# A change to a kernel

A Trainium2 kernel in raw Bass for eight cores. Each change is traced through the code before it is run; then its result is given, and at the end why.

## The kernel

This version passes the check below. Parts that the changes do not touch are left out, as marked.

~~~python
from contextlib import ExitStack
import numpy as np
import concourse.bass as bass
from concourse import mybir
F32 = mybir.dt.float32
F32R = mybir.dt.float32r
BF16 = mybir.dt.bfloat16
I32 = mybir.dt.int32
U32 = mybir.dt.uint32
ALU = mybir.AluOpType
ACT = mybir.ActivationFunctionType
AX_X = mybir.AxisListType.X
NCORES = 8
P = 128
NB, T, D = 4, 256, 256
NT, ND = T // P, D // P
H, KV, DH = 16, 4, 16
REP = H // KV
VW = 2 * DH
QC, KC = H * VW, KV * VW
NG = KV
NU = 2 * NG
LAMBDA_INIT = 0.2
EPS = 1e-5
E1, VOCAB = 4, 12500
E2, INNER = 8, 176
SI = 2 * INNER
HID = E2 * INNER + SI
NCH = (HID + P - 1) // P
LAST = HID - (NCH - 1) * P
MASKED = -1.0e30
C_COS, C_SIN = 0, NT * DH
C_IOTA = C_SIN + NT * DH
C_OWN0, C_OWN1 = C_IOTA + E2, C_IOTA + E2 + 1
C_EPS, C_HALF, C_PLUS_HALF = C_OWN1 + 1, C_OWN1 + 2, C_OWN1 + 3
C_SIGN = C_PLUS_HALF + 1
NCONST = C_SIGN + 2
S_GNW, S_GNB, S_LAM, NSMALL = 0, NG, 2 * NG, 2 * NG + 4 * DH
QA = REP * VW
QB = QC - QA
HGROUPS = [(11, 3), (0, 4), (4, 4), (8, 3)]
NSPLIT = len(HGROUPS) - 1
def build(nc, a, out):
    ctx = ExitStack()
    with ctx:
        def sb(name, shape, dt=F32):
            return ctx.enter_context(nc.sbuf_tensor(name, shape, dt))
        def sem(name):
            return ctx.enter_context(nc.semaphore(name))
# ... lines 50 to 52 left out
        with ExitStack() as raw:
            sgu, gu, dn = (raw.enter_context(nc.sbuf_tensor(name, shape, F32)) for name, shape in shapes)
        sgu_lo, gu_lo, dn_lo = (sb(name + "_lo", shape, F32R) for name, shape in shapes)
        sgu_hi = sb("sgu_hi", shapes[0][1], F32R)
        bias_in, bias = sb("bias_in", [3, 2, 2 * SI]), sb("bias", [1, D])
        const = sb("const", [P, NCONST])
        small = sb("small", [P, NSMALL])
        ident, blk = sb("ident", [P, P]), sb("blk", [P, P])
        ident_r = sb("ident_r", [P, P], F32R)
# ... lines 62 to 74 left out
        own_part = sb("own_part", [P, NG, NT, P])
        own = sb("own", [P, NG, P])
        y = sb("y", [P, NG, P])
        gstat, gmv = sb("gstat", [P, NG, 6]), sb("gmv", [P, NG, 2])
        gtmp = sb("gtmp", [P, 4, NG])
        x_own = sb("x_own", [P, D + 1])
        tok = sb("tok", [P, P], I32)
        reached, routed, half_routed = sb("reached", [P, E1 - 1, P]), sb("routed", [P, E1, P]), sb("half_routed", [P, E1, P])
        xb = sb("xb", [P, 2, D + 1])
# ... lines 84 to 95 left out
        with ExitStack() as lead_in:
            def sb_l(name, shape, dt=F32):
                return lead_in.enter_context(nc.sbuf_tensor(name, shape, dt))
            x_in, xt, wqkv = sb_l("x_in", [P, NT, D]), sb_l("xt", [P, ND, T]), sb_l("wqkv", [P, ND * (QC + 2 * KC)])
            w_at = tuple(ND * n for n in (0, KC, KC + QA, KC + QC, QC + 2 * KC))
            w_k, w_qa, w_qb, w_v = (wqkv[:, a0:a1].rearrange("p (c n) -> p c n", c=ND) for a0, a1 in zip(w_at, w_at[1:]))
            table, rope, qk = sb_l("table", [P, 2, NT, KC]), sb_l("rope", [P, 2, NT, QC + KC]), sb_l("qk", [P, NT, QC + KC])
        gu_hi = sb("gu_hi", shapes[1][1], F32R)
        with ExitStack() as attention:
            def sb_a(name, shape, dt=F32):
                return attention.enter_context(nc.sbuf_tensor(name, shape, dt))
            sums_t, inv_t = sb_a("sums_t", [P, 2 * T]), sb_a("inv_t", [P, 2 * T])
            parts_n = sb_a("parts_n", [P, 2, T])
            qt, kt = sb_a("qt", [P, H, T], F32R), sb_a("kt", [P, 2, KV, T], F32R)
            stack_q = sb_a("stack_q", [P, NT, H, 2, 4, DH], F32R)
            stack_k = sb_a("stack_k", [P, NT, KV, 2, 4, DH], F32R)
            probs_0, probs_1 = sb_a("probs_0", [P, 2, REP, 2, T]), sb_a("probs_1", [P, 2, REP, 2, P])
            v, v_second = sb_a("v", [P, NT, KC]), sb_a("v_second", [P, NT, KC])
        n_whole = HGROUPS[NSPLIT][1]
        dn_hi = sb("dn_hi", [P, NCH - n_whole, D], F32R)
        gate_t, gate_a, hid = sb("gate_t", [P, HID]), sb("gate_a", [P, HID]), sb("hid", [P, HID])
        ht, ht_whole = sb("ht", [P, 2, NCH - n_whole, P], F32R), sb("ht_whole", [P, n_whole, P])
        xm = gate_t[:, 0:ND * E1 * P].rearrange("p (c e t) -> p c e t", c=ND, e=E1)
        hm = gate_a[:, 0:ND * E1 * P].rearrange("p (c e t) -> p c e t", c=ND, e=E1)
        z_tanh, zh = (hid[:, k * D:(k + 1) * D] for k in range(2))
        bank = ctx.enter_context(nc.psum_tensor("bank", [P, 8, 512], F32))
        s_x, s_const, s_wk, s_wq, s_wv, s_small, s_own, s_tok = (
            sem("s_" + n) for n in ("x", "const", "wk", "wq", "wv", "small", "own", "tok"))
        s_wo, s_ctx, s_sgu, s_gu, s_dn, s_bias, s_out = (
            sem("s_" + n) for n in ("wo", "ctx", "sgu", "gu", "dn", "bias", "out"))
        f_ready, i_zero, i_ready, blk_ready, z_ready, c_ready = (
            sem(n) for n in ("f_ready", "i_zero", "i_ready", "blk_ready", "z_ready", "c_ready"))
        lam_sum, lam_exp, lam_ready, gn_ready = (sem(n) for n in ("lam_sum", "lam_exp", "lam_ready", "gn_ready"))
        a_aggr, a_var, a_rstd, a_xc, a_xt_mm, a_xt0, a_xt1 = (
            sem("a_" + n) for n in ("aggr", "var", "rstd", "xc", "xt_mm", "xt0", "xt1"))
        a_table, a_proj, a_v_mm, a_v, a_mul, a_rot, a_rot_b, a_hi, a_lo = (
            sem("a_" + n) for n in ("table", "proj", "v_mm", "v", "mul", "rot", "rot_b", "hi", "lo"))
        a_tk, a_kt0, a_kt1, a_qt1 = (sem("a_" + n) for n in ("tk", "kt0", "kt1", "qt1"))
        a_s, a_max, a_hi_m, a_shift = sem("a_s"), sem("a_max"), sem("a_hi_m"), sem("a_shift")
        a_tr, a_taken, a_kept = sem("a_tr"), sem("a_taken"), sem("a_kept")
        a_sum, a_pv, a_pv_read, a_inv = (
            sem("a_" + n) for n in ("sum", "pv", "pv_read", "inv"))
        a_ao, a_ao_last = sem("a_ao"), sem("a_ao_last")
        t_reached, t_routed = sem("t_reached"), sem("t_routed")
        (g_part, g_half, g_own, g_agg, g_off, g_dev, g_mm, g_eps, g_var, g_cen, g_y, g_y_last,
         g_wo, g_mean) = (
            sem("g_" + n) for n in ("part", "half", "own", "agg", "off", "dev", "mm", "eps", "var", "cen",
                                    "y", "y_last", "wo", "mean"))
        b_x, b_aggr, b_var, b_rstd, b_std, b_xc, b_tr, b_xm, b_xt, b_z, b_act, b_h, b_htr, b_hm, b_y = (
            sem("b_" + n) for n in ("x", "aggr", "var", "rstd", "std", "xc", "tr", "xm", "xt", "z", "act", "h", "htr", "hm",
                                    "y"))
        b_str, b_row, b_up, b_neg, b_re, b_tanh, b_hid, b_ctr, b_ct, b_down, b_out = (
            sem("b_" + n) for n in ("str", "row", "up", "neg", "re", "tanh", "hid", "ctr", "ct", "down", "out"))
        w_hi, w_lo, b_xl, b_cl, b_route, b_shared, b_bias_hi, b_bias, w_sum, w_mean, w_mean_ct = (
            sem(n) for n in ("w_hi", "w_lo", "b_xl", "b_cl", "b_route", "b_shared", "b_bias_hi", "b_bias", "w_sum", "w_mean", "w_mean_ct"))
        dve_done, pool_done = sem("dve_done"), sem("pool_done")
        S_RING, B_RING, SUM_BANK, O_BANK = (0, 1, 2), (3, 4, 5), 6, 7
        inv = bank[:, SUM_BANK, 0:2 * NU]
        XT_BANK, K_BANK, QA_BANK, QB_BANK, V_BANK, KT_BANK = (0, 1), 2, 3, (6, 7), 6, (1, 2)
        DEV_BANK, G_BANK, WO_BANK, WARM_BANK = (0, 4), (1, 3), 0, 2
        XM_BANK, Z_BANK, HM_BANK, Y_BANK, XN_BANK, STD_BANK = (4, 7), (5, 6), (4, 7), 3, (5, 0), 1
        SG_BANK, SU_BANK, EX_BANK, HT_BANK, DN_BANK = 5, 4, (6, 0, 1, 2, 4, 5, 6, 0), (3, 1, 2, 3), 7
        RT_BANK = 3
        top_e, gap, share, weight, first = (bank[:, RT_BANK, 384 + 8 * k:384 + 8 * (k + 1)] for k in range(5))
        ROUTER, SHARED_UP = slice(0, E2), slice(E2, E2 + SI)
        def columns(n):
            return slice(E2 * INNER, HID) if n == 0 else slice((n - 1) * INNER, n * INNER)
        S_USES = 6
        def score_bank(g, i):
            return bank[:, S_RING[(S_USES * g + i) % len(S_RING)], :]
        TR_0, S_00, TR_1, S_01, S_11, QUERY = 0, 1, 3, 4, 6, 8
        FIRST_USES = {TR_0: 2, S_00: 4, S_00 + 1: 5}
        QUERY_USES = ((0, 1), (3, 6))
        QUERIES_DVE = (1, 6, 13, 23)
        def ring_use(g, i):
            if g == 0 and i in FIRST_USES:
                return FIRST_USES[i]
            return 4 + 10 * min(g, 2) + 8 * max(g - 2, 0) + i
        def query_use(g, t):
            return QUERY_USES[g][t] if g < 2 else ring_use(g - 2, QUERY + t)
        def ring_bank(k):
            return bank[:, B_RING[k % len(B_RING)], :]
        def taken(k):
            if k in QUERIES_DVE:
                return a_qt1, QUERIES_DVE.index(k) + 1
            return a_taken, k + 1 - sum(q < k for q in QUERIES_DVE)
        BLOCKS = ((S_00, 0, 0), (S_01, 0, 1), (S_11, 1, 1))
        def prob(g, s, t, l):
            if s == 1:
                return probs_1[:, g % 2, :, l, :]
            return probs_0[:, g % 2, :, l, t * P:(t + 1) * P]
        def parts(j, t):
            if j == 0:
                dst, src, places = stack_k[:, t, :, :, :, :], qk[:, t, QC:], (slice(0, 2), 2)
            else:
                hs, cols = (slice(0, REP), slice(0, QA)) if j == 1 else (slice(REP, H), slice(QA, QC))
                dst, src, places = stack_q[:, t, hs, :, :, :], qk[:, t, cols], (slice(0, 4, 2), 1)
            dst = dst.rearrange("p g l v d -> p (g l) v d")
            return src.rearrange("p (m d) -> p m d", d=DH), dst[:, :, places[0], :], dst[:, :, places[1], :]
        W_SHARED, W_EXPERT, W_DOWN = 0, ND, ND + E2
        def piece(i):
            if i < W_EXPERT:
                return sgu[:, i, :], sgu_hi[:, i, :], sgu_lo[:, i, :]
            if i < W_DOWN:
                e = i - W_EXPERT
                return gu[:, e, :, :], gu_hi[:, e, :, :], gu_lo[:, e, :, :]
            c0, n = HGROUPS[i - W_DOWN]
            o = slice(at(i - W_DOWN), at(i - W_DOWN) + n)
            return dn[:, c0:c0 + n, :], dn_hi[:, o, :], dn_lo[:, c0:c0 + n, :]
        def at(j):
            return sum(n for _, n in HGROUPS[:j])
        def low_piece(engine, i):
            w, hi, lo = piece(i)
            return engine.tensor_tensor(lo, w, hi.bitcast(F32), ALU.subtract)
        HALVES = (slice(0, NG - 1), slice(NG - 1, NG))
        ON_POOL = NG - 2
        def summed_halves(g):
            return (a_ao, g + 1) if g < ON_POOL else (a_ao_last, g - ON_POOL + 1)
        block = ctx.enter_context(nc.Block())
        @block.sync
        def _(sp):
            sp.dma_start(x_in[:, :, :], a["x"]).then_inc(s_x, 16)
            sp.dma_start(const[:, :], a["consts"]).then_inc(s_const, 16)
            sp.dma_start(wqkv[:, w_at[2]:w_at[3]], a["wqkv"][:, w_at[2]:w_at[3]]).then_inc(s_wq, 16)
            sp.dma_start(wqkv[:, w_at[3]:], a["wqkv"][:, w_at[3]:]).then_inc(s_wv, 16)
            sp.dma_start(x_own[:, 0:D], a["x_own"]).then_inc(s_own, 16)
            sp.dma_start(tok[:, :], a["tok"]).then_inc(s_tok, 16)
            sp.dma_start(wo[:, :, 0:D], a["wo"]).then_inc(s_wo, 16)
            sp.dma_start(sgu[:, :, :], a["sgu"]).then_inc(s_sgu, 16)
            sp.dma_start(bias_in[:, :, :], a["bias_in"]).then_inc(s_bias, 16)
            sp.dma_start(bias[:, :], a["bias"]).then_inc(s_bias, 16)
            sp.dma_start(ct[:, :, :, 0:D], a["ctx"]).then_inc(s_ctx, 16)
            for e in range(0, E2, 2):
                sp.dma_start(gu[:, e:e + 2, :, :], a["gu"][:, e:e + 2, :, :]).then_inc(s_gu, 16)
            rows = a["dn"][0:(NCH - 1) * P, :].rearrange("(c p) d -> p c d", p=P)
            sp.dma_start(dn[:, 0:NCH - 1, :], rows).then_inc(s_dn, 16)
            sp.dma_start(dn[0:LAST, NCH - 1, :], a["dn"][(NCH - 1) * P:, :]).then_inc(s_dn, 16)
            sp.wait_ge(b_out, 1)
            sp.dma_start(out, result[:, :]).then_inc(s_out, 16)
            sp.wait_ge(s_out, 16)
        @block.gpsimd
        def _(pool):
            eps, minus_half = const[:, C_EPS:C_EPS + 1], const[:, C_HALF:C_HALF + 1]
            pool.memset(ident[:, :], 0.0).then_inc(i_zero, 1)
            pool.wait_ge(i_zero, 1)
# ... lines 241 to 249 left out
            ins.then_inc(z_ready, 1)
            pool.wait_ge(s_const, 16)
            pool.wait_ge(a_aggr, NT)
            pool.tensor_tensor(var_a[:, :], mv_a[:, :, 1], eps.to_broadcast([P, NT]), ALU.add).then_inc(a_var, 1)
# ... lines 254 to 257 left out
            for k, c0 in enumerate((C_COS, C_SIN)):
                pool.tensor_tensor(
                    table[:, k, :, :].rearrange("p t (m d) -> p t m d", d=DH),
                    const[:, c0:c0 + NT * DH].rearrange("p (t d) -> p t d", t=NT).unsqueeze(2).to_broadcast(
                        [P, NT, KC // DH, DH]),
                    rstd_a[:, :].unsqueeze(2).unsqueeze(3).to_broadcast([P, NT, KC // DH, DH]), ALU.mult
                    ).then_inc(a_table, 1)
            for l in range(2):
                pool.memset(kt[:, l, :, :].bitcast(F32), 0.0).then_inc(z_ready, 1)
            pool.wait_ge(s_small, 16)
            pool.tensor_scalar(gn[:, :, :], small[:, 0:2 * NG].rearrange("p (k g) -> p k g", k=2),
                               1.0 - LAMBDA_INIT, None, ALU.mult).then_inc(gn_ready, 1)
            pool.wait_ge(blk_ready, 1)
            pool.tensor_tensor(centre[:, :], ident[:, :], blk[:, :], ALU.subtract).then_inc(gn_ready, 1)
            def routes():
                pool.wait_ge(s_tok, 16)
                for e in range(1, E1):
                    pool.tensor_scalar(reached[:, e - 1, :], tok[:, :], float(e * (VOCAB // E1)), None, ALU.is_ge
                                       ).then_inc(t_reached, 1)
                pool.tensor_scalar(routed[:, E1 - 1, :], tok[:, :], float((E1 - 1) * (VOCAB // E1)), None, ALU.is_ge
                                   ).then_inc(t_reached, 1)
                pool.tensor_scalar(routed[:, 0, :], tok[:, :], float(VOCAB // E1), None, ALU.is_lt).then_inc(t_reached, 1)
                pool.wait_ge(t_reached, E1 + 1)
                pool.tensor_tensor(routed[:, 1:E1 - 1, :], reached[:, 0:E1 - 2, :], reached[:, 1:, :], ALU.subtract
                                   ).then_inc(t_routed, 1)
                pool.wait_ge(t_routed, 1)
                pool.tensor_tensor(half_routed[:, :, :].rearrange("p e t -> p (e t)"), routed[:, :, :].rearrange("p e t -> p (e t)"),
                                   const[:, C_PLUS_HALF:C_PLUS_HALF + 1].to_broadcast([P, E1 * P]), ALU.mult
                                   ).then_inc(t_routed, 1)
            routes()
            for t in range(NT):
                pool.wait_ge(a_mul, t + 1)
                pool.tensor_tensor(qk[:, t, QA:QC], rope[:, 0, t, QA:QC], rope[:, 1, t, QA:QC], ALU.add
                                   ).then_inc(a_rot_b, 1)
            def shift(g, t):
                pool.wait_ge(a_max, S_USES * g + (2 if t == 0 else S_USES))
                heads = slice(REP * g, REP * (g + 1))
                high, rest = (stack_q[:, t, heads, :, 3, k] for k in range(2))
                pool.tensor_scalar(high, nmax[:, g % 2, t, :, :], 1.0, None, ALU.mult).then_inc(a_hi_m, 1)
                pool.wait_ge(a_hi_m, NT * g + t + 1)
                pool.tensor_tensor(rest, nmax[:, g % 2, t, :, :], high.bitcast(F32), ALU.subtract).then_inc(a_shift, 1)
            def attended(g):
                pool.wait_ge(a_pv_read, g + 1)
                pool.tensor_tensor(ao[:, g, :], parts_n[:, 0, :], parts_n[:, 1, :], ALU.add).then_inc(a_ao, 1)
            def own_tokens(g):
                pool.wait_ge(*summed_halves(g))
                for t, col in ((0, C_OWN0), (1, C_OWN1)):
                    pool.tensor_tensor(own_part[:, g, t, :], ao[:, g, t * P:(t + 1) * P],
                                       const[:, col:col + 1].to_broadcast([P, P]), ALU.mult).then_inc(g_part, 1)
                pool.wait_ge(g_part, 2 * g + 2)
                pool.tensor_tensor(own[:, g, :], own_part[:, g, 0, :], own_part[:, g, 1, :], ALU.add).then_inc(g_own, 1)
            def low(i):
                pool.wait_ge(w_hi, i + 1)
                low_piece(pool, i).then_inc(w_lo, 1)
            def past(g, i):
                first, s, t = BLOCKS[i]
                for l in range(2):
                    pool.wait_ge(*taken(ring_use(g, first + l)))
                    block = prob(g, s, t, l)
                    pool.affine_select(block, block, [[0, REP], [1, P]], ALU.is_ge, 0.0, base=0, channel_multiplier=-1
                                       ).then_inc(a_kept, 1)
            shift(0, 0)
            shift(0, 1)
            for g in range(NG):
# ... lines 322 to 324 left out
                if g == 0:
                    pool.wait_ge(a_v, 1)
                    pool.wait_ge(lam_ready, 1)
                    pool.tensor_tensor(v_second[:, :, :].rearrange("p t c -> p (t c)"),
                                       v[:, :, :].rearrange("p t c -> p (t c)"),
                                       lam[:, 5:6].to_broadcast([P, NT * KC]), ALU.mult).then_inc(a_v, 1)
                for i in ((0,), (1,), (2,), ())[g]:
                    low(i)
# ... lines 333 to 351 left out
            for k in range(2):
# ... lines 353 to 357 left out
                if k == 1:
                    pool.tensor_tensor(std[:, :], var_b[:, k:k + 1], rstd_b[:, k:k + 1], ALU.mult).then_inc(b_std, 1)
                    pool.wait_ge(b_std, 1)
                    pool.tensor_tensor(std_parts[:, 0:2], std[:, :].to_broadcast([P, 2]), const[:, C_SIGN:C_SIGN + 2],
                                       ALU.mult).then_inc(b_std, 1)
                    pool.wait_ge(b_std, 2)
                    pool.tensor_tensor(std_parts[:, 2:3], std[:, :], std_parts[:, 0:1].bitcast(F32), ALU.subtract
                                       ).then_inc(b_std, 1)
                pool.tensor_scalar(half_b[:, k:k + 1], rstd_b[:, k:k + 1], 0.5, None, ALU.mult).then_inc(pool_done, 1)
                pool.wait_ge(pool_done, 2 * k + 1)
                pool.tensor_tensor(half_sq[:, k:k + 1], half_b[:, k:k + 1], rstd_b[:, k:k + 1], ALU.mult
                                   ).then_inc(pool_done, 1)
                if k == 1:
                    pool.wait_ge(pool_done, 2 * k + 2)
                    pool.tensor_scalar(quarter_sq[:, :], half_sq[:, 1:2], 0.5, None, ALU.mult).then_inc(pool_done, 1)
                for i in (range(6, W_DOWN), range(W_DOWN, W_DOWN + NSPLIT))[k]:
                    low(i)
        @block.scalar
        def _(act):
            act.dma_start(wqkv[:, 0:w_at[2]], a["wqkv"][:, 0:w_at[2]]).then_inc(s_wk, 16)
            act.dma_start(small[:, :], a["small"]).then_inc(s_small, 16)
            act.preload_act_table(ACT.Exp)
            act.wait_ge(a_xt_mm, 1)
            act.activation(xt[:, :, 0:P], bank[:, XT_BANK[0], 0:D].rearrange("p (c t) -> p c t", c=ND), ACT.Copy
                           ).then_inc(a_xt0, 1)
            act.wait_ge(lam_sum, 1)
            act.activation(lam[:, 2:4], lam[:, 0:2], ACT.Exp).then_inc(lam_exp, 1)
            def high(j):
                act.wait_ge(a_rot if j < 2 else a_rot_b, j % 2 + 1)
                for t in range(NT) if j < 2 else (j - 2,):
                    src, hi, lo = parts(min(j, 2), t)
                    n = src.shape[1]
                    ins = act.activation(hi, src.unsqueeze(2).to_broadcast([P, n, 2, DH]), ACT.Copy)
                ins.then_inc(a_hi, 1)
            def keys(t):
                act.wait_ge(a_tk, t + 1)
                act.wait_ge(z_ready, 3)
                for l in range(t, 2):
                    r = slice(64 * l, 64 * l + 64)
                    ins = act.activation(kt[r, l, :, t * P:(t + 1) * P],
                                         bank[r, KT_BANK[t], :].rearrange("p (g s) -> p g s", g=KV), ACT.Copy)
                ins.then_inc(a_kt0, 1)
            def queries(g, k):
                act.wait_ge(a_tr, k + 1)
                act.activation(qt[:, REP * g:REP * (g + 1), 0:P], ring_bank(k).rearrange("p (h s) -> p h s", h=REP), ACT.Copy
                               ).then_inc(a_taken, 1)
            def values():
                act.wait_ge(a_v_mm, 1)
                act.wait_ge(a_rstd, 1)
                for t in range(NT):
                    ins = act.activation(v[:, t, :], bank[:, V_BANK, t * KC:(t + 1) * KC], ACT.Copy,
                                         scale=rstd_a[:, t:t + 1])
                ins.then_inc(a_v, 1)
            def shifted(g, t):
                k = ring_use(g, (TR_0, TR_1)[t])
                act.wait_ge(a_tr, k + 1)
                act.activation(qt[:, REP * g:REP * (g + 1), t * P:(t + 1) * P],
                               ring_bank(k).rearrange("p (h s) -> p h s", h=REP), ACT.Copy).then_inc(a_taken, 1)
            def exps(g, i):
                first, s, t = BLOCKS[i]
                if g >= 2:
                    act.wait_ge(a_pv, g - 1)
                for l in range(2):
                    k = ring_use(g, first + l)
                    act.wait_ge(a_tr, k + 1)
                    act.activation(prob(g, s, t, l), ring_bank(k).rearrange("p (h s) -> p h s", h=REP), ACT.Exp,
                                   scale=DH ** -0.5).then_inc(a_taken, 1)
            def high_piece(i):
                w, hi, _ = piece(i)
                act.activation(hi, w, ACT.Copy).then_inc(w_hi, 1)
# ... lines 428 to 454 left out
            def row_means(rows, at, n, sums):
                act.wait_ge(w_sum, sums)
                return act.activation(rows, row_sum[:, at:at + n].rearrange("p (a n) -> p a n", a=rows.shape[1]), ACT.Copy,
                                      scale=1.0 / D)
# ... lines 459 to 473 left out
            for g in range(NG - 1):
                act.wait_ge(g_var, 1)
                act.wait_ge(g_cen, g + 1)
                act.activation(y[:, g, :], own[:, g, :], ACT.Identity, scale=gtmp[:, 3, g:g + 1],
                               bias=gn[:, 1, g:g + 1]).then_inc(g_y, 1)
            def residual(k, b):
                act.wait_ge(b_xc, ND * (k + 1))
                act.activation(xb[:, k, :], bank[:, b, 0:D + 1], ACT.Copy).then_inc(b_x, 1)
# ... lines 482 to 506 left out
            def gate(n):
                src = bank[:, SG_BANK, 0:SI] if n == 0 else bank[:, EX_BANK[n - 1], 0:INNER]
                act.wait_ge(b_up, max(n + 1, 2))
                act.activation(gate_t[:, columns(n)], src, ACT.Tanh, scale=half_b[:, 1:2]).then_inc(b_tanh, 1)
# ... lines 511 to 535 left out
        def _(dve):
            steps, turn = [0], [0]
            def mark(ins):
                ins.then_inc(dve_done, 1)
                steps[0] += 1
            def settle():
                dve.wait_ge(dve_done, steps[0])
            def apart():
                k = turn[0] = (turn[0] + 1) % 64
                dve.tensor_copy(passed[:, k:k + 1], one_col)
            one_col = filler[:, 0:1]
            dve.memset(filler[:, :], 1.0).then_inc(f_ready, 1)
            mark(dve.memset(one[:, :], 1.0))
            dve.memset(ones[:, :], 1.0).then_inc(f_ready, 1)
            mark(dve.memset(blk[:, :], 0.0))
            settle()
            for k in range(P // VW):
                rows = slice(k * VW, (k + 1) * VW)
                ins = dve.memset(blk[rows, rows], 1.0 / VW)
            ins.then_inc(blk_ready, 1)
            mark(dve.memset(dn[LAST:, NCH - 1, :], 0.0))
            dve.wait_ge(s_x, 16)
            before = steps[0]
            for t in range(NT):
                mark(dve.bn_stats(stat_a[:, t, :], x_in[:, t, :]))
            for t in range(NT):
                dve.wait_ge(dve_done, before + t + 1)
                dve.bn_aggr(mv_a[:, t, :], stat_a[:, t, :]).then_inc(a_aggr, 1)
            for t in range(NT):
                dve.wait_ge(a_aggr, t + 1)
                dve.tensor_scalar(x_in[:, t, :], x_in[:, t, :], mv_a[:, t, 0:1], None, ALU.subtract).then_inc(a_xc, 1)
            dve.wait_ge(i_ready, 1)
            dve.tensor_copy(ident_r[:, :], ident[:, :])
            dve.tensor_copy(ident_b[:, :], ident[:, :]).then_inc(c_ready, 1)
            dve.wait_ge(a_xt_mm, 2)
            dve.tensor_copy(xt[:, :, P:], bank[:, XT_BANK[1], 0:D].rearrange("p (c t) -> p c t", c=ND)
                            ).then_inc(a_xt1, 1)
            lams = small[:, S_LAM:].rearrange("p (k d) -> p k d", d=DH)
            dve.wait_ge(s_small, 16)
            for k in range(2):
                mark(dve.tensor_tensor(lams[:, 2 * k, :], lams[:, 2 * k, :], lams[:, 2 * k + 1, :], ALU.mult))
            settle()
            dve.tensor_reduce(lam[:, 0:2], lams[:, 0:4:2, :], AX_X, ALU.add).then_inc(lam_sum, 1)
            def rotate(j, which=range(2)):
                dve.wait_ge(a_proj, j + 1)
                if j < 2:
                    src = bank[:, K_BANK if j == 0 else QA_BANK, 0:NT * P].rearrange("p (t c) -> p t c", t=NT)
                    cols = slice(QC, QC + KC) if j == 0 else slice(0, QA)
                    products = [rope[:, k, :, cols] for k in range(2)]
                    factors = [table[:, k, :, :] for k in range(2)]
                else:
                    src = bank[:, QB_BANK[j - 2], 0:QB].rearrange("p (r c) -> p r c", c=KC)
                    products = [rope[:, k, j - 2, QA:].rearrange("p (r c) -> p r c", c=KC)[:, 0:QB // KC, :] for k in range(2)]
                    factors = [table[:, k, j - 2, :].unsqueeze(1).to_broadcast([P, QB // KC, KC]) for k in range(2)]
                dve.wait_ge(a_table, 2)
                if 0 in which:
# ... lines 592 to 597 left out
                if j < 2:
                    mark(sin)
                    settle()
                    dve.tensor_tensor(qk[:, :, cols], rope[:, 0, :, cols], rope[:, 1, :, cols], ALU.add
                                      ).then_inc(a_rot, 1)
                else:
                    sin.then_inc(a_mul, 1)
            def low(j):
                dve.wait_ge(a_hi, j + 1)
                for t in range(NT) if j < 2 else (j - 2,):
                    src, hi, lo = parts(min(j, 2), t)
                    ins = dve.tensor_tensor(lo, src, hi[:, :, 0, :].bitcast(F32), ALU.subtract)
                ins.then_inc(a_lo, 1)
            def keys():
                dve.wait_ge(a_tk, 2)
                dve.wait_ge(z_ready, 3)
                dve.tensor_copy(kt[0:64, 0, :, P:], bank[0:64, KT_BANK[1], :].rearrange("p (g s) -> p g s", g=KV)
                                ).then_inc(a_kt1, 1)
            def queries(g):
                k = query_use(g, 1)
                dve.wait_ge(a_tr, k + 1)
                dve.tensor_copy(qt[:, REP * g:REP * (g + 1), P:], ring_bank(k).rearrange("p (h s) -> p h s", h=REP)
                                ).then_inc(a_qt1, 1)
            def maxima(g, i):
                dve.wait_ge(a_s, S_USES * g + i + 1)
                if i < 2:
                    out = nmax[:, g % 2, 0, 2 * i:2 * i + 2, :].rearrange("p h l -> p (h l)")
                else:
                    out = nmax[:, g % 2, 1, i - 2, :]
                n = out.shape[1]
                dve.tensor_reduce(out, score_bank(g, i).rearrange("p (m s) -> p m s", m=n), AX_X, ALU.max, negate=True
                                  ).then_inc(a_max, 1)
            def invert(g):
                dve.wait_ge(a_sum, g + 1)
                mark(dve.transpose(sums_t[:, :], bank[:, SUM_BANK, :]))
                settle()
                mark(dve.reciprocal(inv, sums_t[:, 0:2 * T:VW]))
                settle()
                dve.transpose(inv_t[:, :].rearrange("p (b r) -> p b r", r=VW),
                              inv.unsqueeze(2).to_broadcast([P, 2 * NU, VW])).then_inc(a_inv, 1)
            def normalise(g):
                dve.wait_ge(a_inv, g + 1)
                dve.wait_ge(a_pv, g + 1)
                if g > 0:
                    dve.wait_ge(*summed_halves(g - 1))
                dve.tensor_tensor(parts_n[:, :, :].rearrange("p l t -> p (l t)"), bank[:, O_BANK, :], inv_t[:, :], ALU.mult
                                  ).then_inc(a_pv_read, 1)
            def add_halves(g):
                dve.wait_ge(a_pv_read, g + 1)
                dve.tensor_tensor(ao[:, g, :], parts_n[:, 0, :], parts_n[:, 1, :], ALU.add).then_inc(a_ao_last, 1)
            def row_sums(loaded, rows, at, n, first=0):
                dve.wait_ge(loaded, 16)
                dve.tensor_reduce(row_sum[:, at:at + n], rows[:, first:first + n, 0:D], AX_X, ALU.add).then_inc(w_sum, 1)
            def group_stats(g):
                dve.wait_ge(*summed_halves(g))
                mark(dve.bn_stats(gstat[:, g, :], ao[:, g, :]))
            def group_aggr(g):
                settle()
                apart()
                dve.bn_aggr(gmv[:, g, :], gstat[:, g, :]).then_inc(g_agg, 1)
            def group_means(k, gs):
                dve.wait_ge(g_off, k + 1)
                dev = bank[:, DEV_BANK[k], gs]
                dve.tensor_scalar(gtmp[:, 1, gs], dev, dev, None, ALU.mult).then_inc(g_dev, 1)
            def group_vars(k, gs):
                dve.wait_ge(g_mm, k + 1)
                dve.tensor_scalar(gtmp[:, 2, gs], bank[:, G_BANK[k], 0:2 * NG].rearrange("p (g s) -> p g s", s=2)[:, gs, 1],
                                  EPS, None, ALU.add).then_inc(g_eps, 1)
                mark(dve.tensor_copy(gtmp[:, 0, gs], bank[:, G_BANK[k], 0:2 * NG].rearrange("p (g s) -> p g s", s=2)[:, gs, 0]))
            def centred(g):
                dve.tensor_scalar(own[:, g, :], own[:, g, :], gtmp[:, 0, g:g + 1], gn[:, 0, g:g + 1], ALU.subtract,
                                  ALU.mult).then_inc(g_cen, 1)
# ... lines 670 to 738 left out
            def norm(k):
                src = bank[:, (WO_BANK, Y_BANK)[k], :]
                for c in range(ND):
                    cols = slice(c * P, (c + 1) * P)
                    dve.tensor_scalar(xc[:, k, cols], src[:, cols], src[:, D:D + 1], None, ALU.subtract).then_inc(b_xc, 1)
            def norm_stats(k):
                dve.wait_ge(b_xc, ND * (k + 1))
                mark(dve.bn_stats(stat_b[:, k, :], xc[:, k, :]))
            def variance(k):
                dve.bn_aggr(mv_b[:, k, :], stat_b[:, k, :]).then_inc(b_aggr, 1)
            FIRST_HALF, SECOND_HALF = slice(0, E1 // 2), slice(E1 // 2, E1)
            def masked(dst, src, mask, done, halves=(FIRST_HALF, SECOND_HALF)):
                for es in halves:
                    dve.tensor_tensor(dst[:, es, :], src.unsqueeze(1).to_broadcast([P, E1 // 2, P]), mask[:, es, :],
                                      ALU.mult).then_inc(done, 1)
# ... lines 754 to 778 left out
            norm_stats(1)
            settle()
            apart()
            variance(1)
# ... lines 783 to 787 left out
            def gated(n):
                src = bank[:, SG_BANK, 0:SI] if n == 0 else bank[:, EX_BANK[n - 1], 0:INNER]
                dve.wait_ge(b_tanh, n + 1)
                mark(dve.scalar_tensor_tensor(gate_a[:, columns(n)], gate_t[:, columns(n)], 1.0, src, ALU.add, ALU.mult))
                done.append(steps[0])
            def hidden(n):
                up = bank[:, SU_BANK, SHARED_UP] if n == 0 else bank[:, EX_BANK[n - 1], INNER:2 * INNER]
                dve.wait_ge(dve_done, done[n])
                if n == 0:
                    dve.wait_ge(b_shared, 1)
                dve.scalar_tensor_tensor(hid[:, columns(n)], gate_a[:, columns(n)],
                                         half_sq[:, 1:2] if n == 0 else comb[:, n - 1:n], up, ALU.mult, ALU.mult
                                         ).then_inc(b_hid, 1)
            def low_hidden(j):
                c0, n = HGROUPS[j]
                dve.wait_ge(b_ct, j + 1)
                whole = n - (c0 + n == NCH)
                src = bank[:, HT_BANK[j], 0:n * P].rearrange("p (c t) -> p c t", c=n)
                hi, lo = (ht[:, k, at(j):at(j) + n, :] for k in range(2))
                ins = dve.tensor_tensor(lo[:, 0:whole, :], src[:, 0:whole, :], hi[:, 0:whole, :].bitcast(F32),
                                        ALU.subtract)
                if whole < n:
                    ins = dve.tensor_tensor(lo[0:LAST, whole, :], src[0:LAST, whole, :],
                                            hi[0:LAST, whole, :].bitcast(F32), ALU.subtract)
                ins.then_inc(b_cl, 1)
            dve.wait_ge(b_route, 1)
            dve.wait_ge(b_x, 2)
            mark(dve.max(top[:, :], bank[:, SU_BANK, ROUTER]))
            settle()
            apart()
            mark(dve.max_index(top_i[:, :], top[:, :], bank[:, SU_BANK, ROUTER]))
            mark(dve.tensor_scalar(gap[:, 0:1], top[:, 0:1], top[:, 1:2], None, ALU.subtract))
            settle()
            mark(dve.tensor_copy(top_e, top_i[:, :]))
            dve.tensor_scalar(gap[:, 1:2], top[:, 1:2], top[:, 0:1], None, ALU.subtract).then_inc(b_neg, 1)
            dve.wait_ge(b_re, 1)
            dve.wait_ge(pool_done, 5)
            mark(dve.tensor_scalar(weight[:, 0:2], share[:, 0:2], 1.0, quarter_sq[:, :], ALU.add, ALU.mult))
            settle()
            apart()
            iota = const[:, C_IOTA:C_IOTA + E2]
            mark(dve.tensor_scalar(first, iota, top_e[:, 0:1], weight[:, 0:1], ALU.is_equal, ALU.mult))
            mark(dve.tensor_scalar(second[:, :], iota, top_e[:, 1:2], weight[:, 1:2], ALU.is_equal, ALU.mult))
            settle()
            mark(dve.tensor_tensor(comb[:, :], first, second[:, :], ALU.add))
            gated(0)
# ... lines 834 to 837 left out
                if n < E2:
                    gated(n + 1)
                hidden(n)
                if n in (3, 6, 8):
                    low_hidden((3, 6, 8).index(n))
            dve.wait_ge(b_x, 2)
            dve.wait_ge(b_down, 1)
            dve.tensor_tensor(result[:, :], bank[:, DN_BANK, 0:D], xb[:, 1, 0:D], ALU.add).then_inc(b_out, 1)
        @block.tensor
        def _(pe):
            def warm(b, n):
                for _ in range(n):
                    pe.matmul(bank[:, b, :], filler[:, 0:P], filler[:, :], start=True, stop=True)
            def transposed(o, src, n):
                for c in range(n):
                    last = pe.transpose(o[:, c * P:(c + 1) * P], src[:, c * P:(c + 1) * P], ident[:, :])
                return last
            pe.wait_ge(f_ready, 1)
            warm(7, 8)
            pe.wait_ge(i_ready, 1)
            for t in range(NT):
                pe.wait_ge(a_xc, t + 1)
                transposed(bank[:, XT_BANK[t], :], x_in[:, t, :], ND).then_inc(a_xt_mm, 1)
            def projection(t, o, w, cs=range(ND)):
                pe.wait_ge((a_xt0, a_xt1)[t], 1)
                for c in cs:
                    last = pe.matmul(o, xt[:, c, t * P:(t + 1) * P], w[:, c, :], start=c == 0, stop=c == ND - 1)
                return last
            def keys(t):
                pe.wait_ge(z_ready, 3)
                pe.wait_ge(a_lo, 1)
                for g in range(KV):
                    last = pe.matmul(bank[:, KT_BANK[t], g * P:(g + 1) * P],
                                     stack_k[:, t, g, :, :, :].rearrange("p l v d -> p (l v d)"), ident_r[:, :],
                                     start=True, stop=True)
                last.then_inc(a_tk, 1)
            def transposed_queries(g, t, k):
                if k >= len(B_RING):
                    pe.wait_ge(*taken(k - len(B_RING)))
                for h in range(REP):
                    last = pe.matmul(ring_bank(k)[:, h * P:(h + 1) * P],
                                     stack_q[:, t, REP * g + h, :, :, :].rearrange("p l v d -> p (l v d)"),
                                     ident_r[:, :], start=True, stop=True)
                last.then_inc(a_tr, 1)
            def queries(g, t):
                pe.wait_ge(a_lo, 2 if g == 0 else 3 + t)
                transposed_queries(g, t, query_use(g, t))
            def shifted(g, t):
                pe.wait_ge(a_shift, NT * g + t + 1)
                transposed_queries(g, t, ring_use(g, (TR_0, TR_1)[t]))
# ... lines 888 to 903 left out
            def scores_t(g, i, l):
                first, s, t = BLOCKS[i]
                k = ring_use(g, first + l)
                pe.wait_ge(*taken(k - len(B_RING)))
                pe.wait_ge(*taken(ring_use(g, (TR_0, TR_1)[t])))
                o = ring_bank(k).rearrange("p (h s) -> p h s", h=REP)
                masked = s == t and g == NG - 1
                if masked:
                    pe.matmul(o, mask[:, :], ident_b[:, :].unsqueeze(1).to_broadcast([P, REP, P]), start=True, stop=False,
                              skip_group_check=True)
                pe.matmul(o, kt[:, l, g, s * P:(s + 1) * P], qt[:, REP * g:REP * (g + 1), t * P:(t + 1) * P],
                          start=not masked, stop=True, skip_group_check=True).then_inc(a_tr, 1)
            def weighted(g, o, weights, s):
                for l, w in enumerate(weights):
                    for h in range(REP):
                        dst = bank[VW * h:VW * (h + 1), o, l * T:(l + 1) * T]
                        if s == 0:
                            last = pe.matmul(dst, w, probs_0[:, g % 2, h, l, :], start=l == 0, stop=False,
                                             skip_group_check=True)
                        else:
                            last = pe.matmul(dst[:, P:], w, probs_1[:, g % 2, h, l, :], start=False, stop=True,
                                             skip_group_check=True)
                return last
# ... lines 927 to 942 left out
            def valued(g, s):
                if s == 0:
                    pe.wait_ge(*(a_v, 2) if g == 0 else (a_pv_read, g))
                last = weighted(g, O_BANK, [x[:, s, VW * g:VW * (g + 1)] for x in (v, v_second)], s)
                if s == 1:
                    last.then_inc(a_pv, 1)
            def outputs(g):
                for part in (summed, valued):
                    for s in range(NT):
                        part(g, s)
            def group_mean(k, gs):
                pe.wait_ge(g_agg, gs.stop)
                n = slice(2 * gs.start, 2 * gs.stop)
                pe.matmul(bank[:, DEV_BANK[k], gs], centre[:, :], gmv[:, gs, 0], start=True, stop=True,
                          skip_group_check=True).then_inc(g_off, 1)
                pe.matmul(bank[:, G_BANK[k], n], blk[:, :], gmv[:, gs, :].rearrange("p g s -> p (g s)"), start=True,
                          stop=False, skip_group_check=True)
            def group_var(k, gs):
                pe.wait_ge(g_dev, k + 1)
                pe.matmul(bank[:, G_BANK[k], 2 * gs.start + 1:2 * gs.stop:2], blk[:, :], gtmp[:, 1, gs], start=False, stop=True,
                          skip_group_check=True).then_inc(g_mm, 1)
            pe.wait_ge(s_wk, 16)
            for t in range(NT):
                last = projection(t, bank[:, K_BANK, t * KC:(t + 1) * KC], w_k)
            last.then_inc(a_proj, 1)
            for t in range(NT):
                last = projection(t, bank[:, QA_BANK, t * QA:(t + 1) * QA], w_qa)
            last.then_inc(a_proj, 1)
            pe.wait_ge(s_wq, 16)
            projection(0, bank[:, QB_BANK[0], 0:QB], w_qb).then_inc(a_proj, 1)
            projection(1, bank[:, QB_BANK[1], 0:QB], w_qb, range(ND - 1))
            pe.wait_ge(c_ready, 2)
            keys(0)
            keys(1)
            queries(0, 0)
            queries(0, 1)
            projection(1, bank[:, QB_BANK[1], 0:QB], w_qb, range(ND - 1, ND)).then_inc(a_proj, 1)
            pe.wait_ge(a_kt0, 1)
            scores(0, 0)
            scores(0, 1)
            pe.wait_ge(a_kt0, NT)
            pe.wait_ge(a_kt1, 1)
            scores(0, 2)
            pe.wait_ge(s_wv, 16)
            pe.wait_ge(a_mul, 1)
            for t in range(NT):
                last = projection(t, bank[:, V_BANK, t * KC:(t + 1) * KC], w_v)
            last.then_inc(a_v_mm, 1)
            scores(0, 3)
# ... lines 992 to 1041 left out
            group_mean(0, HALVES[0])
            warm(WARM_BANK, 2)
            group_var(0, HALVES[0])
            pe.wait_ge(w_mean, 1)
            pe.matmul(bank[:, WO_BANK, 0:D + 1], ident[:, :], x_own[:, :], start=True, stop=False, skip_group_check=True)
            warm(WARM_BANK, 4)
            group_mean(1, HALVES[1])
            warm(WARM_BANK, 1)
            group_var(1, HALVES[1])
            pe.wait_ge(w_mean, 2)
# ... lines 1052 to 1056 left out
            def gates(h, cs, es=range(E1)):
                cols = slice(h * P, (h + 1) * P)
                for c in cs:
                    for e in es:
                        pe.wait_ge(b_xm, 2 * c + 1 + e // (E1 // 2))
                        last = pe.matmul(bank[:, Z_BANK[h], 0:P], xm[:, c, e, :], ct[:, c, e, cols],
                                         start=c == 0 and e == 0, stop=c == ND - 1 and e == E1 - 1)
                if c == ND - 1 and e == E1 - 1:
                    last.then_inc(b_z, 1)
            def downs(c, es):
                pe.wait_ge(w_mean_ct, 1 + c)
                for e in es:
                    pe.wait_ge(b_hm, 2 * c + 1 + e // (E1 // 2))
                    last = pe.matmul(bank[:, Y_BANK, 0:D + 1], hm[:, c, e, :], ct[:, c, e, :], start=False,
                                     stop=c == ND - 1 and e == E1 - 1, skip_group_check=True)
                return last
            def centred_t(k, banks):
                for c in range(ND):
                    pe.wait_ge(b_xc, ND * k + c + 1)
                    pe.transpose(bank[:, banks[c], 0:P], xc[:, k, c * P:(c + 1) * P], ident[:, :]).then_inc(b_tr, 1)
            def gated_t(h):
                pe.wait_ge(b_h, h + 1)
                pe.transpose(bank[:, HM_BANK[h], 0:P], zh[:, h * P:(h + 1) * P], ident[:, :]).then_inc(b_htr, 1)
# ... lines 1080 to 1098 left out
            def low_part(i):
                pe.wait_ge(w_lo, i + 1)
            def high_rows(o, lhs, rhs, start):
                pe.matmul(o, lhs, rhs[0], start=start, stop=False, skip_group_check=True)
                pe.matmul(o, lhs, rhs[1], start=False, stop=False, skip_group_check=True)
            def split(o, lhs, rhs, start, stop):
                high_rows(o, lhs[0], rhs, start)
                return pe.matmul(o, lhs[1], rhs[0], start=False, stop=stop, skip_group_check=True)
            def deviations():
                pe.wait_ge(b_std, 3)
                pe.transpose(bank[0:3, STD_BANK, 0:P], std_parts[:, :].bitcast(F32), ident[:, :]).then_inc(b_str, 1)
            def shared_bias(o, k):
                return pe.matmul(o, std_rows[:, :], bias_rows[:, k * SI:(k + 1) * SI], start=False,
                                 stop=True, skip_group_check=True)
            def shared_product(o, cols):
                for c in range(ND):
                    low_part(W_SHARED + c)
                    pe.wait_ge(b_xt, c + 1)
                    high_rows(o, xnt[:, 0, c, :], (sgu_hi[:, c, cols], sgu_lo[:, c, cols]), c == 0)
                for c in range(ND):
                    pe.wait_ge(b_xl, c + 1)
                    last = pe.matmul(o, xnt[:, 1, c, :], sgu_hi[:, c, cols], start=False, stop=False,
                                     skip_group_check=True)
                return last
# ... lines 1123 to 1125 left out
            def expert(n):
                low_part(W_EXPERT + n - 1)
                if n > 4:
                    pe.wait_ge(b_hid, 1 if n < 7 else n - 5)
                for c in range(ND):
                    last = split(bank[:, EX_BANK[n - 1], 0:2 * INNER], [xnt[:, k, c, :] for k in range(2)],
                                 (gu_hi[:, n - 1, c, :], gu_lo[:, n - 1, c, :]), c == 0, c == ND - 1)
                last.then_inc(b_up, 1)
            def hidden_t(j, ready):
                c0, n = HGROUPS[j]
                pe.wait_ge(b_hid, ready)
                if j == NSPLIT:
                    pe.wait_ge(b_cl, 1)
                for c in range(c0, c0 + n):
                    r = P if c < NCH - 1 else LAST
                    last = pe.transpose(bank[0:r, HT_BANK[j], (c - c0) * P:(c - c0 + 1) * P], hid[:, c * P:c * P + r],
                                        ident[:, :])
                last.then_inc(b_ctr, 1)
# ... lines 1144 to 1195 left out
def by_partition(w):
    return np.ascontiguousarray(w.reshape(w.shape[0] // P, P, w.shape[1]).transpose(1, 0, 2))
def kernel(**inputs):
# ... lines 1199 to 1225 left out
    aps = {name: nc.dram_tensor("dram_" + name, arr.shape, mybir.dt.from_np(arr.dtype), kind="ExternalInput").ap()
           for name, arr in in_maps[0].items()}
    out = nc.dram_tensor("out", (P, D), F32, kind="ExternalOutput").ap()
# ... lines 1229 to 1233 left out
~~~

## The check

Each version is built for the chip and then run in the instruction-level simulator with its race detector on. The run must end, and the outputs must be finite and agree with the reference within bounds. A version can fail by a data race, a semaphore race, a deadlock, NaN or inf, wrong values, a read of memory that it has not written, or a refusal by the build. The simulator fills memory that was never written with NaN and refuses most reads of bytes that still belong to an earlier tile.

## Change 1, to the kernel above

~~~diff
--- before.py
+++ after.py
@@ -119,8 +119,8 @@
         hm = gate_a[:, 0:ND * E1 * P].rearrange("p (c e t) -> p c e t", c=ND, e=E1)
         z_tanh, zh = (hid[:, k * D:(k + 1) * D] for k in range(2))
         bank = ctx.enter_context(nc.psum_tensor("bank", [P, 8, 512], F32))
-        s_x, s_const, s_wk, s_wq, s_wv, s_small, s_own, s_tok = (
-            sem("s_" + n) for n in ("x", "const", "wk", "wq", "wv", "small", "own", "tok"))
+        s_x, s_x1, s_const, s_wk, s_wq, s_wv, s_small, s_own, s_tok = (
+            sem("s_" + n) for n in ("x", "x1", "const", "wk", "wq", "wv", "small", "own", "tok"))
         s_wo, s_ctx, s_sgu, s_gu, s_dn, s_bias, s_out = (
             sem("s_" + n) for n in ("wo", "ctx", "sgu", "gu", "dn", "bias", "out"))
         f_ready, i_zero, i_ready, blk_ready, z_ready, c_ready = (
@@ -214,7 +214,8 @@
         block = ctx.enter_context(nc.Block())
         @block.sync
         def _(sp):
-            sp.dma_start(x_in[:, :, :], a["x"]).then_inc(s_x, 16)
+            for t in range(NT):
+                sp.dma_start(x_in[:, t, :], a["x"][:, t, :]).then_inc((s_x, s_x1)[t], 16)
             sp.dma_start(const[:, :], a["consts"]).then_inc(s_const, 16)
             sp.dma_start(wqkv[:, w_at[2]:w_at[3]], a["wqkv"][:, w_at[2]:w_at[3]]).then_inc(s_wq, 16)
             sp.dma_start(wqkv[:, w_at[3]:], a["wqkv"][:, w_at[3]:]).then_inc(s_wv, 16)
@@ -374,9 +375,9 @@
                     low(i)
         @block.scalar
         def _(act):
+            act.preload_act_table(ACT.Exp)
             act.dma_start(wqkv[:, 0:w_at[2]], a["wqkv"][:, 0:w_at[2]]).then_inc(s_wk, 16)
             act.dma_start(small[:, :], a["small"]).then_inc(s_small, 16)
-            act.preload_act_table(ACT.Exp)
             act.wait_ge(a_xt_mm, 1)
             act.activation(xt[:, :, 0:P], bank[:, XT_BANK[0], 0:D].rearrange("p (c t) -> p c t", c=ND), ACT.Copy
                            ).then_inc(a_xt0, 1)
@@ -554,14 +555,11 @@
                 ins = dve.memset(blk[rows, rows], 1.0 / VW)
             ins.then_inc(blk_ready, 1)
             mark(dve.memset(dn[LAST:, NCH - 1, :], 0.0))
-            dve.wait_ge(s_x, 16)
-            before = steps[0]
             for t in range(NT):
+                dve.wait_ge((s_x, s_x1)[t], 16)
                 mark(dve.bn_stats(stat_a[:, t, :], x_in[:, t, :]))
-            for t in range(NT):
-                dve.wait_ge(dve_done, before + t + 1)
+                settle()
                 dve.bn_aggr(mv_a[:, t, :], stat_a[:, t, :]).then_inc(a_aggr, 1)
-            for t in range(NT):
                 dve.wait_ge(a_aggr, t + 1)
                 dve.tensor_scalar(x_in[:, t, :], x_in[:, t, :], mv_a[:, t, 0:1], None, ALU.subtract).then_inc(a_xc, 1)
             dve.wait_ge(i_ready, 1)
@@ -853,7 +851,7 @@
                     last = pe.transpose(o[:, c * P:(c + 1) * P], src[:, c * P:(c + 1) * P], ident[:, :])
                 return last
             pe.wait_ge(f_ready, 1)
-            warm(7, 8)
+            warm(7, 13)
             pe.wait_ge(i_ready, 1)
             for t in range(NT):
                 pe.wait_ge(a_xc, t + 1)
@@ -963,11 +961,11 @@
                           skip_group_check=True).then_inc(g_mm, 1)
             pe.wait_ge(s_wk, 16)
             for t in range(NT):
-                last = projection(t, bank[:, K_BANK, t * KC:(t + 1) * KC], w_k)
-            last.then_inc(a_proj, 1)
-            for t in range(NT):
-                last = projection(t, bank[:, QA_BANK, t * QA:(t + 1) * QA], w_qa)
-            last.then_inc(a_proj, 1)
+                last_k = projection(t, bank[:, K_BANK, t * KC:(t + 1) * KC], w_k)
+                if t == NT - 1:
+                    last_k.then_inc(a_proj, 1)
+                last_q = projection(t, bank[:, QA_BANK, t * QA:(t + 1) * QA], w_qa)
+            last_q.then_inc(a_proj, 1)
             pe.wait_ge(s_wq, 16)
             projection(0, bank[:, QB_BANK[0], 0:QB], w_qb).then_inc(a_proj, 1)
             projection(1, bank[:, QB_BANK[1], 0:QB], w_qb, range(ND - 1))
~~~

### Trace

1. Hunks in order.
 - (a) Semaphores: `s_x1` joins the `s_` tuple.
 - (b) Sync: the one `x_in` load becomes two, `x_in[:, t, :]` from `a["x"][:, t, :]`, on `s_x` and `s_x1`.
 - (c) Scalar: `preload_act_table` moves ahead of the two DMA starts.
 - (d) Vector: three loops over `t` (statistics, aggregate, subtract) become one, with `settle()` in place of `before + t + 1`. It touches `stat_a`, `mv_a`, `x_in`, `dve_done`, `a_aggr`, `a_xc`.
 - (e) Tensor: `warm(7, 8)` becomes `warm(7, 13)`, in bank 7.
 - (f) Tensor: the K and QA projections interleave by token tile, in banks 2 and 3, with `a_proj` increments.

2. Hunk (a). The left side has nine names: s_x, s_x1, s_const, s_wk, s_wq, s_wv, s_small, s_own, s_tok. The generator has nine strings in the same order: x, x1, const, wk, wq, wv, small, own, tok. Unpacking matches and no name shifts onto another's use. The printed semaphore lists hold 114 names with the new one, against the 256 on the core, of which some are reserved, so one more likely fits.

3. Hunk (b). `x_in` is `[P, NT, D]` = [128, 2, 256]. For t = 0 the destination is [128, 256] at columns 0 to 255 of each partition; for t = 1 it is 256 to 511. Together they cover the old load. The source is indexed with three subscripts. The host line that shapes `a["x"]` is in the left-out part of `kernel`; the former copy into a three-dimensional destination fits a [128, 2, 256] source. Could a wait be met by the wrong DMA? With one shared semaphore, partial increments of two DMAs in flight could mix, a hazard the Trainium skill's DMA page describes. Here `(s_x, s_x1)[t]` gives each DMA its own semaphore, each rising once to 16, and each wait is for 16. The wait for tile t therefore means that all of that tile has landed.

4. Does anything else rely on `s_x` meaning both tiles? The printed readers of `x_in` are the Vector loop and the PE `transposed(bank[:, XT_BANK[t], :], x_in[:, t, :], ND)`, which waits `a_xc >= t + 1`. No other printed line names `s_x`. The Vector loop waits on both semaphores, so the second tile is not read under the first one's count.

5. Hunk (c). The Scalar queue now runs the preload, `wqkv` DMA, `small` DMA, then `wait_ge(a_xt_mm, 1)`. The preload waits on no semaphore and its move changes no count. `s_wk` and `s_small` still rise to 16, only later. `Exp` is still requested before the first printed activation.

6. Hunk (d), t = 0. Let n be `steps[0]` after the marked memsets; the last of these, `dn[LAST:, NCH - 1, :]`, is included. `wait_ge(s_x, 16)`, then `bn_stats` writes `stat_a[:, 0, :]` and its mark makes `steps[0]` = n+1. `settle()` waits `dve_done >= n+1`. The marked instructions so far number exactly n+1, so that count needs every one of them, the statistics included. `bn_aggr` then reads `stat_a[:, 0, :]`, writes `mv_a[:, 0, :]`, and brings `a_aggr` to 1. `wait_ge(a_aggr, 1)` precedes `tensor_scalar`, whose pointer scalar is `mv_a[:, 0, 0:1]`. The Trainium skill's Vector engine page warns that a same-engine [P,1] statistic read with no semaphore is stale; here the wait stands between producer and consumer. The subtract writes `x_in[:, 0, :]` in place after `bn_stats` has finished reading it, and raises `a_xc` to 1.

7. t = 1, the last trip. `wait_ge(s_x1, 16)`, then `bn_stats` reads columns 256 to 511 while the t = 0 subtract may still be writing columns 0 to 255: disjoint bytes. Its mark gives n+2, `settle()` waits n+2, `bn_aggr` raises `a_aggr` to 2, the wait is for 2, and the subtract raises `a_xc` to 2. Could `a_aggr >= 2` be met without the second aggregate? Only these two instructions increment it in the printed code. Pool's `wait_ge(a_aggr, NT)` still sees both `mv_a` rows. The removed name `before` has no other printed use, though some Vector lines are left out.

8. Is there a cycle between Vector and PE? Vector's new waits need only DMAs and its own earlier instructions. PE's transpose of tile 0 needs `a_xc >= 1`, available before the second DMA lands. Vector waits `a_xt_mm >= 2` only after both subtracts. The printed chain runs forward only.

9. Hunk (e). `filler` is written before `f_ready` reaches 1, which PE waits for. Thirteen matmuls, each start and stop, write 512 fp32 columns, exactly bank 7. Later users of bank 7 are `QB_BANK[1]` and `O_BANK`, both first written by PE matmuls with `start`. The Trainium skill's PSUM page says matmuls complete in program order, so added warm writes land before those; printed readers of bank 7 wait on semaphores incremented by still later matmuls.

10. Hunk (f), by hand. `a_xt0` is awaited; K0 writes bank 2 columns 0 to 127 with c = 0 start and c = 1 stop; QA0 writes bank 3 columns 0 to 127. `a_xt1` is awaited; K1 writes bank 2 columns 128 to 255 and increments `a_proj` to 1; QA1 writes bank 3 columns 128 to 255 and makes it 2. Does interleaving break an accumulation group? By the PSUM page, a start clears bits of its own bank, not data. K0's group is closed before K1's start, QA0's before QA1's, and K and QA sit in different banks, so no group is open when its bank is cleared.

11. Weights: `wqkv[:, 0:w_at[2]]` covers both `w_k` and `w_qa`, and `s_wk >= 16` precedes the loop. Neither operand is read early.

12. Readers of the results. `rotate(0)` waits `a_proj >= 1` and reads bank 2 columns 0 to 255: K0 and K1 are complete, since K0 is earlier on PE. At that moment PE may write QA1 into bank 3, a different bank, so no collision. `rotate(1)` waits 2, by which time QA1 is complete. `last_k` takes one increment at t = 1 only and `last_q` one after the loop, so later counts 3 and 4 for the QB halves are unchanged.

13. Collisions with the copies. Vector's copy to `xt[:, :, P:]` reads bank 1 while PE may now also write bank 3 for QA0; Scalar's read of bank 0 has ended before K0 through `a_xt0`. K0 and QA0 read only `xt` columns 0 to 127, the half Scalar wrote. `keys(1)` rewrites bank 2 after `a_lo >= 1`; that follows `a_hi`, whose high part waits for `a_rot`, so the bank 2 read by `rotate(0)` has ended.

14. Weighing. No fault stands. The riskiest new access is the in-place subtract of tile 0 while tile 1 is still arriving; it is closed by the separate `(s_x, s_x1)[t]` waits, `settle()` and `wait_ge(a_aggr, t + 1)`. What remains is the unseen source shape and the left-out Vector lines. The forecast is a pass.

Verdict before the run: it passes the check (chance of passing: 94 in 100).

### Result

The version passed the check. It also gave the right result on a Trainium2 chip.

## Why change 1 passed

A near version failed with a semaphore race:

~~~text
SemaphoreRace: DVE (I-462) waits for semaphore $100 s_x >= 16, which can be met by SP (I-52) (incremented it to 16) and also by SP (I-53) (incremented it to 32): on hardware the wait may pass after either.
~~~

From that version to this one:

~~~diff
--- before.py
+++ after.py
@@ -120,6 +120,6 @@
         z_tanh, zh = (hid[:, k * D:(k + 1) * D] for k in range(2))
         bank = ctx.enter_context(nc.psum_tensor("bank", [P, 8, 512], F32))
-        s_x, s_const, s_wk, s_wq, s_wv, s_small, s_own, s_tok = (
-            sem("s_" + n) for n in ("x", "const", "wk", "wq", "wv", "small", "own", "tok"))
+        s_x, s_x1, s_const, s_wk, s_wq, s_wv, s_small, s_own, s_tok = (
+            sem("s_" + n) for n in ("x", "x1", "const", "wk", "wq", "wv", "small", "own", "tok"))
         s_wo, s_ctx, s_sgu, s_gu, s_dn, s_bias, s_out = (
             sem("s_" + n) for n in ("wo", "ctx", "sgu", "gu", "dn", "bias", "out"))
@@ -216,5 +216,5 @@
         def _(sp):
             for t in range(NT):
-                sp.dma_start(x_in[:, t, :], a["x"][:, t, :]).then_inc(s_x, 16)
+                sp.dma_start(x_in[:, t, :], a["x"][:, t, :]).then_inc((s_x, s_x1)[t], 16)
             sp.dma_start(const[:, :], a["consts"]).then_inc(s_const, 16)
             sp.dma_start(wqkv[:, w_at[2]:w_at[3]], a["wqkv"][:, w_at[2]:w_at[3]]).then_inc(s_wq, 16)
@@ -557,5 +557,5 @@
             mark(dve.memset(dn[LAST:, NCH - 1, :], 0.0))
             for t in range(NT):
-                dve.wait_ge(s_x, 16 * (t + 1))
+                dve.wait_ge((s_x, s_x1)[t], 16)
                 mark(dve.bn_stats(stat_a[:, t, :], x_in[:, t, :]))
                 settle()
~~~

The easiest place to break is the split load of `x_in`: two DMAs now feed a loop that starts on tile 0 while tile 1 may still be arriving. What keeps it right is `.then_inc((s_x, s_x1)[t], 16)` matched by `dve.wait_ge((s_x, s_x1)[t], 16)`: each semaphore has one DMA and climbs once to 16.

The near version put both DMAs on `s_x` and waited for `16 * (t + 1)`. The message names DVE (I-462) waiting for 16, which SP (I-52), bringing it to 16, or SP (I-53), bringing it to 32, can meet. The message says that on hardware the wait may pass after either; the DMA page of the Trainium skill gives the mechanism: a DMA's 16 is made of separate increments from engines that finish independently, so the second DMA's early ones can fill the count while part of tile 0 has not landed. `bn_stats` could then read partitions of `x_in[:, 0, :]` that have not landed.

The fused loop holds through `settle()`, which counts every marked instruction up to the statistics, and `dve.wait_ge(a_aggr, t + 1)`, which stands between `bn_aggr` and the subtract that reads `mv_a[:, t, 0:1]`. On the tensor queue, K1 still brings `a_proj` to 1 and QA1 to 2, so both rotations keep their meaning.

The trace in hindsight. The forecast was right. Step 3 decided it: it asked whether the wait could be met by the wrong DMA and closed that on one semaphore per DMA, the very fault of the near version. Steps 6 and 7 close the fused loop and step 12 the `a_proj` counts; recounted, they hold. Step 9 is false in its list of later users of bank 7: besides `QB_BANK[1]` and `O_BANK`, `XM_BANK[1]`, `HM_BANK[1]` and `DN_BANK` are also bank 7, and the printed write to `HM_BANK[h]` is a `pe.transpose`. Its conclusion stands, since the extra warm matmuls come first on the tensor queue and PSUM writes there land in issue order. Step 3 left the shape of `a["x"]` to a left-out line of `kernel`, and steps 7 and 14 left other uses of `before` to unseen Vector lines; the pass settles both.

To carry over. When one DMA is split into several in flight and a consumer waits for them one by one, check that every increment of a wait's semaphore that the wait does not count is ordered after the wait or after the increments it counts, as one semaphore per DMA ensures; on a shared semaphore, a threshold below the total of the DMAs in flight does not tell which transfer has landed.
